# A change to a kernel

A Trainium2 kernel in raw Bass. Each change is traced through the code before it is run; then its result is given, and at the end why.

## The inputs

From the reference program:

~~~python
kernel_name = 'mk_conv_seq_d2_conv_nchw128_r2_482877'
~~~

The reference program's inputs, by name, type and shape:

~~~text
x: float32 [8, 64, 64, 64]
L0_conv_k_td: float32 [9, 64, 64]
L0_conv_k_dt: float32 [9, 64, 64]
L0_conv_k_lr: float32 [9, 64, 64]
L0_conv_k_rl: float32 [9, 64, 64]
L1_conv_gn1_w: float32 [64]
L1_conv_gn1_b: float32 [64]
L1_conv_w_qkv: float32 [384, 64]
L1_conv_w_out: float32 [64, 128]
L1_conv_gn2_w: float32 [64]
L1_conv_gn2_b: float32 [64]
~~~

## The kernel

This version passes the check below. Parts that the changes do not touch are left out, as marked.

~~~python
import numpy as np
import concourse.bass as bass
from concourse import mybir
from contextlib import ExitStack
F32 = mybir.dt.float32
F16 = mybir.dt.float16
ALU = mybir.AluOpType
ACT = mybir.ActivationFunctionType
B, C, H, W = 8, 64, 64, 64
KW = 9
P = 2 * C
J = W // 2
HALO = 2
TAPS = 2 * HALO + 1
ROW = B * J
STEPS = H - 1
GROUPS = 2
GB = B // GROUPS
SLOTS = 3
LOW_SCALE = 256.0
PROJ_SCALE = 2.0
BODY = 9
LONG_BODY = 21
RAW_ROWS = 7
RAW_SLOTS = 3
RAW_FIRST = 2
RAW_B = RAW_ROWS * W + 2
assert H == W and STEPS % BODY == 0 and LONG_BODY == RAW_ROWS * RAW_SLOTS and STEPS % LONG_BODY == 0
HEADS, DH = 4, 32
assert HEADS * DH == P
NW = W * J
CHUNK = 512
NCHUNK = NW // CHUNK
UNITS = 2 * NCHUNK
KBANKS = NW // 2 // P
EPS_GN, EPS_ATTN = 1e-5, 1e-6
SUBS = 4
SUB = CHUNK // SUBS
HALVES = slice(0, J // 2), slice(J // 2, J)
BLOCKS = STEPS // BODY
TAP_ORDER = (HALO, 0, 1, 3, 4)
def columns(d):
    off = d - HALO
    return slice(max(0, -off), J - max(0, off)), slice(max(0, off), J + min(0, off))
def constants():
    p = np.arange(P)
    head = p // DH
    group = (p % C) // 2
    row = np.arange(SUBS * DH)
    places = SUBS * head[:, None] + (row // DH)[None, :] == (row % DH)[None, :]
    return np.concatenate([np.eye(P), head[:, None] == head[None, :], (group[:, None] == group[None, :]) / 4.0,
                           places], axis=1).astype(np.float32)
def build(nc, x, k_td, k_dt, k_lr, k_rl, gn1_w, gn1_b, w_qkv, w_out, gn2_w, gn2_b, consts, out):
    with ExitStack() as ctx:
        def sb(name, shape, dt=F32):
            return ctx.enter_context(nc.sbuf_tensor(name, shape, dt))
        def sem(name):
            return ctx.enter_context(nc.semaphore(name))
# ... lines 59 to 65 left out
        split = parts[:, :].rearrange("p (r k n) -> p r k n", r=2, k=2)
        rows_h = sb("rows_h", [P, H, B, J])
        cols_w = sb("cols_w", [P, W * B * J])
        bank = [ctx.enter_context(nc.psum_tensor(f"bank{n}", [P, 512], F32)) for n in range(8)]
        conv = ((bank[0], bank[4], bank[6]), (bank[1], bank[5], bank[7]))
        key_ps, tok_ps, acc_ps, query_ps, small_ps, out_ps = bank[0:2], bank[2], bank[3], bank[4:6], bank[6], bank[7]
# ... lines 72 to 74 left out
        cols = cols_w[:, :].rearrange("p (w b j) -> p w b j", w=W, b=B)
# ... lines 76 to 81 left out
        yn = sb("yn", [P, 2, NW])
        wts = yn[:, :, :].rearrange("p r n -> p (r n)")[:, 0:4 * TAPS * P].rearrange("p (s t n) -> p s t n", s=4, t=TAPS)
        tok = sb("tok", [P, 2, 512])
        kp = sb("kp", [P, 4, 512])
        ex = sb("ex", [P, 4, 512])
        fin = sb("fin", [P, J, W])
        fin_last = flat_h[:, 2 * UNITS * CHUNK:2 * UNITS * CHUNK + J * W].rearrange("p (j w) -> p j w", j=J)
        cst = sb("cst", [P, 3 * P + SUBS * DH])
        ident, same_head, group_mean, head_of = (cst[:, 0:P], cst[:, P:2 * P], cst[:, 2 * P:3 * P],
                                                 cst[:, 3 * P:3 * P + SUBS * DH])
# ... lines 92 to 96 left out
        half = sb("half", [P, B])
# ... lines 98 to 100 left out
        w_two_high = sb("w_two_high", [P, 2, P], F16)
        w_two_low = sb("w_two_low", [P, 2, P], F16)
        ident_16 = sb("ident_16", [P, P], F16)
        w_v = sb("w_v", [P, P])
        w_o = sb("w_o", [P, C])
        norm = sb("norm", [P, 4])
        stats = tok[:, :, :].rearrange("p r n -> p (r n)")[:, 0:B * (2 * BLOCKS - 1) * 6]\
            .rearrange("p (b s k) -> p b s k", b=B, s=2 * BLOCKS - 1)
        agg = sb("agg", [P, B, 2])
        dev = sb("dev", [P, B])
        spread = sb("spread", [P, B])
        scale1 = sb("scale1", [P, B])
        bias1 = sb("bias1", [P, 1])
        shift1 = sb("shift1", [P, B])
# ... lines 115 to 139 left out
        saved = sem("saved")
        stored = sem("stored")
        consts_loaded, norm_loaded, proj_loaded = sem("consts_loaded"), sem("norm_loaded"), sem("proj_loaded")
        wt_done, wt_ready = sem("wt_done"), sem("wt_ready")
        stat_ready, stat_done = sem("stat_ready"), sem("stat_done")
        chain = sem("chain")
        high_part, low_part = sem("high_part"), sem("low_part")
        first_yn, first_high, first_low = sem("first_yn"), sem("first_high"), sem("first_low")
        yn_ready, tok_done, tok_ready = sem("yn_ready"), sem("tok_done"), sem("tok_ready")
        key_done, key_exp, kp_ready, acc_used = sem("key_done"), sem("key_exp"), sem("kp_ready"), sem("acc_used")
        query_done, query_exp, qp_ready = sem("query_done"), sem("query_exp"), sem("qp_ready")
        acc_read, small_done, small_read = sem("acc_read"), sem("small_done"), sem("small_read")
        recip_ready, normed, norm2 = sem("recip_ready"), sem("normed"), sem("norm2")
        bounced = sem("bounced")
        passed = sem("passed")
        var_ready, scale_ready = sem("var_ready"), sem("scale_ready")
# ... lines 156 to 159 left out
        def at_least(eng, s, n):
            if not isinstance(n, int) or n > 0:
                eng.wait_ge(s, n)
        def settled(eng):
            eng.sem_inc(passed, 1)
        def load_weights(eng, s, k):
            for pi, po, tap, pair in ((0, 0, 0, 0), (1, 1, 0, 0), (1, 0, 1, 0), (0, 1, 1, 1)):
                n = TAPS - tap
                eng.dma_start(wts[pi * C:(pi + 1) * C, s, pair:pair + n, po * C:(po + 1) * C],
                              k[tap:KW:2, :, :].rearrange("t i o -> i t o")).then_inc(wts_loaded[s], 16)
        def split_weights(eng, k):
            eng.wait_ge(wts_loaded[k], 64)
            eng.wait_ge(blanked, 1)
            eng.tensor_copy(w_high[:, k], wts[:, k]).then_inc(w_high_ready[k], 1)
            eng.wait_ge(w_high_ready[k], 1)
            eng.tensor_tensor(wts[:, k], wts[:, k], w_high[:, k], ALU.subtract).then_inc(w_high_ready[k], 1)
            eng.wait_ge(w_high_ready[k], 2)
            eng.tensor_scalar(w_low[:, k], wts[:, k], LOW_SCALE, None, ALU.mult).then_inc(w_low_ready[k], 1)
        def small_step(b, n):
            if isinstance(b, int):
                return n + 1 if b == 1 else 6 * b - 8 + (n - 3 if b == B + 1 else n + 1)
            return b * 6 + (n - 7)
        def chunk_of(i):
            return slice(i * CHUNK, (i + 1) * CHUNK)
        def has_next(b, cur):
            return cur and not (isinstance(b, int) and b == B - 1)
        def low_of(eng, b, par):
            at_least(eng, high_part, b + 1)
            eng.tensor_tensor(split[:, par, 1], yn[:, par], split[:, par, 0], ALU.subtract).then_inc(low_part, 1)
        def batches(eng, body):
            for b in (0, 1):
                body(b, b % 2, True, b >= 1, False)
            with eng.Fori(0, (B - 4) // 2) as n:
                for i in range(2):
                    body(n * 2 + (2 + i), i, True, True, True)
            for b in (B - 2, B - 1):
                body(b, b % 2, True, True, True)
            body(B, 0, False, True, True)
            body(B + 1, 1, False, False, True)
        def one_head(m, h):
            src = bounce[m, SUBS * h:SUBS * (h + 1), :]
            return bass.AP(tensor=src.tensor, offset=src.offset, ap=[[0, DH], [DH * SUB, UNITS // 2], [1, CHUNK]])
        bounce = nc.dram_tensor("bounce", (2, P, SUB), F32).ap()
# ... lines 203 to 207 left out
            def load_raw(n, first, last, loaded):
                s, h0 = n % RAW_SLOTS, 1 + n * RAW_ROWS
                for half in range(2):
                    at = 1 - half
                    sp.dma_start(raw[half * C:(half + 1) * C, s, :, at + first * W:at + last * W],
                                 x[:, :, h0 + first:h0 + last, :].rearrange("b c h w -> c b (h w)")).then_inc(loaded, 16)
# ... lines 214 to 233 left out
            def broadcast(c, m):
                at_least(sp, recip_ready, 2 * c + m + 1)
                settled(sp)
                at_least(sp, recip_sent[m], 64 * c)
                settled(sp)
                sp.dma_start(bounce[m], recip[:, m, :]).then_inc(bounced, 16)
                at_least(sp, bounced, 16 * (2 * c + m + 1))
                settled(sp)
                at_least(sp, normed, UNITS * c)
                for h in range(HEADS):
                    sp.dma_start(recip_b[h * DH:(h + 1) * DH, 4 * m:4 * m + 4, :], one_head(m, h))\
                      .then_inc(recip_sent[m], 16)
            def store(c, rows, fin=fin):
                for d in range(2):
                    dst = out[bass.ds(c, 1), :, :, :] if not isinstance(c, int) else out[c:c + 1]
                    dst = dst.rearrange("o c (j d) w -> d (o c) j w", d=2)[d]
                    sp.dma_start(dst[:, rows, :], fin[d * C:(d + 1) * C, rows, :]).then_inc(stored, 16)
# ... lines 251 to 275 left out
        def _(pool):
# ... lines 277 to 279 left out
            nc.gpsimd.memset(row_of_ones[:], 1.0)
            nc.gpsimd.memset(first_rows[:], 0.0).then_inc(cleared, 1)
            pool.wait_ge(cleared, 1)
            for d in range(2):
                nc.gpsimd.memset(first_rows[d * C:d * C + 1, :], 1.0).then_inc(cleared, 1)
            pool.wait_ge(cleared, 3)
            nc.gpsimd.memset(minus_one[:], -1.0)
            nc.gpsimd.memset(part[:], 1.0 / DH)
            nc.gpsimd.memset(half[:], -0.5).then_inc(zeroed, 1)
            for k in range(1, 4):
                split_weights(pool, k)
            pool.wait_ge(var_ready, 1)
            nc.gpsimd.tensor_tensor(scale1[:, :], dev[:, :], half[:, :], ALU.pow).then_inc(scale_ready, 1)
            pool.wait_ge(scale_ready, 1)
            nc.gpsimd.tensor_scalar(scale1[:, :], scale1[:, :], norm[:, 0:1], 1.0 / PROJ_SCALE, ALU.mult,
                                    ALU.mult).then_inc(scale_ready, 1)
            def normalise_units(b, par, m):
                at_least(pool, recip_sent[m], 64 * b)
                for u in range(4 * m, 4 * m + 4):
                    nc.gpsimd.tensor_tensor(qp[:, 1 - par, u, :], qp[:, 1 - par, u, :], recip_b[:, u, :],
                                            ALU.mult).then_inc(normed, 1)
            def iteration(b, par, cur, prev, pp):
                if cur and prev:
                    normalise_units(b, par, 0)
                if pp:
                    at_least(pool, small_read, small_step(b, 5))
                    nc.gpsimd.tensor_tensor(scale2[:, par:par + 1], dev2[:, 1:2], half[:, 0:1], ALU.pow)\
                        .then_inc(scale_ready, 1)
                    at_least(pool, scale_ready, 2 * b - 1)
                    settled(pool)
                    nc.gpsimd.tensor_scalar(scale2[:, par:par + 1], scale2[:, par:par + 1], norm[:, 2:3], None,
                                            ALU.mult).then_inc(scale_ready, 1)
                    at_least(pool, scale_ready, 2 * b)
                    settled(pool)
                    nc.gpsimd.tensor_scalar(shift2[:, par:par + 1], dev2[:, 3:4], scale2[:, par:par + 1],
                                            norm[:, 3:4], ALU.mult, ALU.add).then_inc(affine_ready, 1)
                if cur and prev:
                    normalise_units(b, par, 1)
                if pp and prev:
                    at_least(pool, affine_done, b - 1)
                    at_least(pool, stored, b * 32 - 63)
                    nc.gpsimd.tensor_tensor(
                        fin[:, :, :].rearrange("p j w -> p w j"),
                        proj[:, par, :].rearrange("p (w j) -> p w j", j=J),
                        cols[:, :, bass.ds(b - 2, 1), :].rearrange("p w o j -> p w (o j)"), ALU.add)\
                        .then_inc(fin_ready, 1)
            batches(pool, iteration)
        @block.tensor
        def _(pe):
            for k in range(4):
                rows = (1, 64, 128, 191)[k]
                pe.wait_ge(w_high_ready[k], 1)
                with pe.Fori(0, STEPS - BODY + 1, BODY) as s:
                    for u in range(BODY):
                        for g in range(GROUPS):
                            pe.wait_ge(high_ready[g], s + (rows + u))
                            for part_n, (rows_16, ready, w) in enumerate(
# ... lines 337 to 339 left out
                                if ready is not None:
                                    pe.wait_ge(ready[g], s + (rows + u))
                                for d in TAP_ORDER:
                                    to, of = columns(d)
                                    last = nc.tensor.matmul(conv_rows[g][u % SLOTS][:, :, to], w[:, k, d, :],
                                                            rows_16[:, u % SLOTS, g * GB:(g + 1) * GB, of],
                                                            start=part_n == 0 and d == HALO,
                                                            stop=part_n == 2 and d == TAP_ORDER[-1])
                            last.then_inc(conv_done[g], 1)
            pe.wait_ge(zeroed, 1)
            pe.wait_ge(consts_loaded, 16)
            pe.wait_ge(proj_loaded, 48)
            for n in range(3):
                nc.tensor.transpose(tok_ps[:, n * P:(n + 1) * P], wl[:, n].rearrange("p d c -> p (d c)"), ident)
            nc.tensor.transpose(acc_ps[:, 0:C], wol[:, :], cst[0:C, 0:C]).then_inc(wt_done, 1)
            for n, v in enumerate((agg[:, :, 0], spread[:, :])):
                pe.wait_ge(stat_ready, n + 1)
                nc.tensor.matmul(small_ps[:, n * B:(n + 1) * B], group_mean, v, start=True, stop=True)\
                    .then_inc(stat_done, 1)
            def token_major(b, par, i):
                first = isinstance(b, int) and b == 0
                if first and i == 0:
                    pe.wait_ge(wt_ready, 2)
                if first and i < NCHUNK - 1:
                    pe.wait_ge(first_low, i + 1)
                elif first or i == 0:
                    at_least(pe, low_part, b + 1)
                at_least(pe, tok_ready, 4 * b + i)
                for n in range(4):
                    at = (4 * i + n) * P
                    for k in range(2):
                        t = nc.tensor.matmul(tok_ps[:, n * P:(n + 1) * P], split[:, par, k, at:at + P],
                                             ident_16[:, :], start=n == k == 0, stop=k == 1, skip_group_check=True)
                t.then_inc(tok_done, 1)
            def keys(b, par, i):
                at_least(pe, kp_ready, KBANKS * b + 2 * i)
                for d in range(2):
                    nc.tensor.matmul(key_ps[d][:, :], first_rows[rows_of[d], :], row_of_ones[rows_of[d], :],
                                     start=True, stop=False)
                for n in range(4):
                    at = (4 * i + n) * P
                    for k, w in ((0, w_two_high), (0, w_two_low), (1, w_two_high)):
                        for d in range(2):
                            last = nc.tensor.matmul(key_ps[d][:, n * P:(n + 1) * P], split[rows_of[d], par, k, at:at + P],
                                                    w[rows_of[d], 1], start=False, stop=n == 3 and k == 1)
                            if n == 3 and k == 1:
                                last.then_inc(key_done, 1)
            def queries(b, par, i):
                at_least(pe, qp_ready, UNITS * b + 2 * i)
                for d in range(2):
                    nc.tensor.matmul(query_ps[d][:, :], first_rows[rows_of[d], :], row_of_ones[rows_of[d], :],
                                     start=True, stop=False)
                for k, w in ((0, w_two_high), (0, w_two_low), (1, w_two_high)):
                    for d in range(2):
                        last = nc.tensor.matmul(query_ps[d][:, :], w[rows_of[d], 0],
                                                split[rows_of[d], par, k, i * CHUNK:(i + 1) * CHUNK],
                                                start=False, stop=k == 1)
                        if k == 1:
                            last.then_inc(query_done, 1)
# ... lines 399 to 413 left out
            def small(b, n, prev):
                at_least(pe, small_read, small_step(b, n) - 1)
                if n == 0 or not prev and n == 4:
                    at_least(pe, proj_read, NCHUNK * (b - 2) + 2)
                if n == 0:
                    at_least(pe, acc_read, b)
                    for d in range(2):
                        nc.tensor.matmul(small_ps[:, 0:P], acc_s[:, d * P:(d + 1) * P], part[:, :],
                                         start=d == 0, stop=d == 1)
                    last = nc.tensor.matmul(small_ps[:, P:2 * P], w_v[:, :], acc_g[:, :], start=True, stop=True)
                if n == 2:
                    last = nc.tensor.matmul(small_ps[:, 0:C], kv[:, :], w_o[:, :], start=True, stop=True)
                if n >= 4:
                    at_least(pe, stat_ready, 2 * (b - 2) + n - 1)
                    last = nc.tensor.matmul(small_ps[:, 0:1], group_mean, agg2[:, 0:1] if n == 4 else dev2[:, 2:3],
                                            start=True, stop=True)
                last.then_inc(small_done, 1)
            def denominators(b, par, m):
                at_least(pe, small_read, small_step(b, 2 * m + 1) - 1)
                at_least(pe, qp_ready, UNITS * (b - 1) + 4 * m + 4)
                for s in range(SUBS):
                    for u in range(4):
                        last = nc.tensor.matmul(small_ps[DH * u:DH * (u + 1), 0:SUB], den_w[:, s * DH:(s + 1) * DH],
                                                qp[:, 1 - par, 4 * m + u, s * SUB:(s + 1) * SUB],
                                                start=s == 0, stop=s == SUBS - 1)
                last.then_inc(small_done, 1)
            def output(c, cpar, i):
                at_least(pe, proj_read, NCHUNK * c + (0, 0, 1, 3)[i])
                if isinstance(c, int) and c == B - 1:
                    pe.wait_ge(normed_last, 2 * i + 2)
                else:
                    at_least(pe, normed, UNITS * c + 2 * i + 2)
                for d in range(2):
                    last = nc.tensor.matmul(proj_ps[i][d * C:(d + 1) * C, :], mix[:, :],
                                            qp[:, cpar, 2 * i + d, :], start=True, stop=True)
                last.then_inc(proj_done, 1)
            def iteration(b, par, cur, prev, pp):
                for i in range(4):
                    if cur:
                        token_major(b, par, i)
                        keys(b, par, i)
                    if i == 0 and pp:
                        output(b - 2, par, 2)
                    if i < 2 and prev:
                        small(b, 2 * i, prev)
                    if cur and i == 3:
                        gather(b, 2)
                    if cur:
                        queries(b, par, i)
                    if i == 0 and pp:
                        output(b - 2, par, 3)
                    if cur and i in (1, 2):
                        gather(b, i - 1)
                    if i < 2 and prev:
                        denominators(b, par, i)
                    if i == 2 and pp:
                        small(b, 4, prev)
                    if i == 3 and pp:
                        small(b, 5, prev)
                    if i == 3 and prev:
                        at_least(pe, small_read, small_step(b, 2))
                        output(b - 1, 1 - par, 0)
                    if cur and i == 3:
                        gather(b, 3)
                    if i == 3 and prev:
                        at_least(pe, small_read, small_step(b, 5 if pp else 3))
                        output(b - 1, 1 - par, 1)
            batches(pe, iteration)
        @block.vector
        def _(dve):
            def row_low_part(slot, g, rows):
                gb = slice(g * GB, (g + 1) * GB)
                dve.wait_ge(row_ready[g], rows)
                nc.vector.tensor_tensor(low[:, slot, gb, :], state[:, slot, gb, :],
                                        high[:, slot, gb, :], ALU.subtract).then_inc(low_ready[g], 1)
            def start(g, rows, src):
                gb = slice(g * GB, (g + 1) * GB)
                nc.vector.tensor_copy(high[:, 0, gb, :], src).then_inc(high_ready[g], 1)
                nc.vector.tensor_copy(state[:, 0, gb, :], src).then_inc(row_ready[g], 1)
                row_low_part(0, g, rows)
            def step(u, g, rows, add, beside):
                slot = (u + 1) % SLOTS
                gb = slice(g * GB, (g + 1) * GB)
                for to, ready in ((high[:, slot, gb, :], high_ready), (state[:, slot, gb, :], row_ready)):
                    nc.vector.scalar_tensor_tensor(
                        out=to, in0=conv[g][u % SLOTS][:, 0:GB * J].rearrange("p (b j) -> p b j", b=GB), scalar=0.0, in1=add,
                        op0=ALU.max, op1=ALU.add).then_inc(ready[g], 1)
                beside(g)
                row_low_part(slot, g, rows)
# ... lines 503 to 508 left out
            for k in range(4):
# ... lines 510 to 517 left out
                def steps(n, stat=None):
                    s = n * body
                    down = n * -body + (H - 2)
                    for u in range(body):
                        if k == 0 and u % RAW_ROWS == 0:
                            dve.wait_ge(raw_loaded[u // RAW_ROWS], n * 32 + 32)
                        if k == 0 and u == RAW_FIRST:
                            dve.wait_ge(rest_loaded, n * 32 + 32)
                        dve.wait_ge(saved, s + max(save + u - 2, (1, 0, 0, 190)[k]))
                        for g in range(GROUPS):
                            gb = slice(g * GB, (g + 1) * GB)
# ... lines 529 to 542 left out
                else:
                    steps(0)
                    with dve.Fori(1, BLOCKS) as n:
                        def stat(b, g):
                            first, count = ((0, BODY // 2), (BODY // 2, BODY - BODY // 2))[g]
                            nc.vector.bn_stats(stats[:, b, bass.ds(n * 2 + (g - 2), 1), :].rearrange("p o s -> p (o s)"),
                                               cols[:, bass.ds(n * -BODY + (W + first), count), b, :])
                        steps(n, stat)
            def link(ins, count):
                ins.then_inc(chain, 1)
                dve.wait_ge(chain, count)
            dve.wait_ge(saved, 254)
            dve.wait_ge(norm_loaded, 16 * 8)
            nc.vector.tensor_scalar(bias1[:, :], norm[:, 1:2], 1.0 / PROJ_SCALE, None, ALU.mult)
            for b in range(B):
                last = nc.vector.bn_stats(stats[:, b, 2 * BLOCKS - 2, :], cols[:, 0:W - (BLOCKS - 1) * BODY, b, :])
            link(last, 1)
            for b in range(B):
                last = nc.vector.bn_aggr(agg[:, b, :], stats[:, b, :, :].rearrange("p n s -> p (n s)"))
            last.then_inc(stat_ready, 1)
            dve.wait_ge(wt_ready, 1)
            nc.vector.tensor_tensor(w_two_low[:, :, :], w_two[:, :, :], w_two_high[:, :, :], ALU.subtract)\
                .then_inc(wt_ready, 1)
            dve.wait_ge(stat_ready, 1)
            dve.wait_ge(stat_done, 1)
            mean1, var1 = small_ps[:, 0:B], small_ps[:, B:2 * B]
            link(nc.vector.scalar_tensor_tensor(out=dev[:, :], in0=mean1, scalar=-1.0, in1=agg[:, :, 0],
                                                op0=ALU.mult, op1=ALU.add), 2)
            link(nc.vector.tensor_tensor(dev[:, :], dev[:, :], dev[:, :], ALU.mult), 3)
            nc.vector.tensor_tensor(spread[:, :], dev[:, :], agg[:, :, 1], ALU.add).then_inc(stat_ready, 1)
            dve.wait_ge(stat_done, 2)
            nc.vector.tensor_scalar(dev[:, :], var1, EPS_GN, None, ALU.add).then_inc(var_ready, 1)
            dve.wait_ge(scale_ready, 2)
            link(nc.vector.scalar_tensor_tensor(out=shift1[:, :], in0=mean1, scalar=-1.0, in1=scale1[:, :],
                                                op0=ALU.mult, op1=ALU.mult), 4)
            link(nc.vector.tensor_scalar(shift1[:, :], shift1[:, :], bias1[:, :], None, ALU.add), 5)
            def normalise(b, par):
                at_least(dve, query_done, UNITS * (b - 1))
                one = lambda v: v[:, bass.ds(b, 1)]
                nc.vector.tensor_scalar(yn[:, par, :].rearrange("p (w j) -> p w j", j=J),
                                        cols[:, :, bass.ds(b, 1), :].rearrange("p w o j -> p w (o j)"),
                                        one(scale1), one(shift1), ALU.mult, ALU.add).then_inc(yn_ready, 1)
            def keys(b, i):
                for m in (2 * i, 2 * i + 1):
                    at_least(dve, key_exp, KBANKS * b + m + 1)
                    at_least(dve, acc_used, 4 * b + m // 2 - 1)
                    nc.vector.scalar_tensor_tensor(out=kp[:, m % 4, :], in0=ex[:, m % 2, :], scalar=1.0,
                                                   in1=key_ps[m % 2][:, :], op0=ALU.min, op1=ALU.max)\
                        .then_inc(kp_ready, 1)
            def queries(b, par, i):
                for u in (2 * i, 2 * i + 1):
                    at_least(dve, query_exp, UNITS * b + u + 1)
                    at_least(dve, proj_done, NCHUNK * (b - 2) + i + 1)
                    nc.vector.scalar_tensor_tensor(out=qp[:, par, u, :], in0=ex[:, 2 + u % 2, :], scalar=1.0,
                                                   in1=query_ps[u % 2][:, :], op0=ALU.min, op1=ALU.max)\
                        .then_inc(qp_ready, 1)
            def small(b, n):
                at_least(dve, small_done, small_step(b, n))
                if n == 0:
                    nc.vector.tensor_tensor(den_w[:, :], small_ps[:, 0:P], head_of, ALU.mult)
                    nc.vector.tensor_tensor(kv[:, :], small_ps[:, P:2 * P], same_head, ALU.mult).then_inc(small_read, 1)
                if n == 2:
                    nc.vector.tensor_copy(mix[:, :], small_ps[:, 0:C]).then_inc(small_read, 1)
                if n == 4:
                    at_least(dve, affine_ready, b - 1)
                    mean2 = small_ps[:, 0:1]
                    nc.vector.tensor_scalar(dev2[:, 3:4], mean2, -1.0, None, ALU.mult)
                    nc.vector.scalar_tensor_tensor(out=dev2[:, 0:1], in0=mean2, scalar=-1.0, in1=agg2[:, 0:1],
                                                   op0=ALU.mult, op1=ALU.add).then_inc(small_read, 1)
                    at_least(dve, small_read, small_step(b, n))
                    nc.vector.tensor_scalar(dev2[:, 2:3], dev2[:, 0:1], dev2[:, 0:1], agg2[:, 1:2],
                                            ALU.mult, ALU.add).then_inc(stat_ready, 1)
                if n == 5:
                    nc.vector.tensor_scalar(dev2[:, 1:2], small_ps[:, 0:1], EPS_GN, None, ALU.add)\
                        .then_inc(small_read, 1)
                if n in (1, 3):
                    m = n // 2
                    at_least(dve, recip_ready, 2 * (b - 1) + m)
                    nc.vector.tensor_scalar(den[:, :], small_ps[:, 0:SUB], EPS_ATTN, None, ALU.add).then_inc(small_read, 1)
                    at_least(dve, small_read, small_step(b, n))
                    at_least(dve, bounced, 16 * (2 * (b - 2) + m + 1))
                    nc.vector.reciprocal(recip[:, m, :], den[:, :]).then_inc(recip_ready, 1)
            def output_stats(b, par, prev):
                for i in range(NCHUNK):
                    if i == 0 or not prev:
                        at_least(dve, proj_read, NCHUNK * (b - 1) if prev else NCHUNK * (b - 2) + i + 1)
                    last = nc.vector.bn_stats(stats2[:, i, :], proj[:, par, i * CHUNK:(i + 1) * CHUNK])
                last.then_inc(norm2, 1)
                at_least(dve, norm2, b - 1)
                settled(dve)
                nc.vector.bn_aggr(agg2[:, :], stats2[:, :, :].rearrange("p n s -> p (n s)")).then_inc(stat_ready, 1)
            def iteration(b, par, cur, prev, pp):
                for i in range(4):
                    if i == 3 and pp:
                        small(b, 4)
                    if cur:
                        keys(b, i)
                    if i < 2 and prev:
                        small(b, 2 * i)
                    if i == 3 and pp:
                        small(b, 5)
                    if cur:
                        queries(b, par, i)
                    if i < 2 and prev:
                        small(b, 2 * i + 1)
                    if i == 1 and pp:
                        output_stats(b, par, prev)
                    if i == 0 and has_next(b, cur):
                        normalise(b + 1, 1 - par)
                    if i == 2 and has_next(b, cur):
                        low_of(dve, b + 1, 1 - par)
                if prev and not cur:
                    last_normalised(b, par)
                if pp and not prev:
                    last_residual(b, par)
            def last_normalised(b, par):
                for u in range(UNITS):
                    if u % 4 == 0:
                        dve.wait_ge(recip_sent[u // 4], 64 * b)
                    nc.vector.tensor_tensor(qp[:, 1 - par, u, :], qp[:, 1 - par, u, :], recip_b[:, u, :],
                                            ALU.mult).then_inc(normed_last, 1)
            def last_residual(b, par):
                for h, rows in enumerate(HALVES):
                    dve.wait_ge(affine_done, b - 1 + h)
                    nc.vector.tensor_tensor(
                        fin_last[:, rows, :].rearrange("p j w -> p w j"),
                        proj[:, par, :].rearrange("p (w j) -> p w j", j=J)[:, :, rows],
                        cols[:, :, b - 2, rows], ALU.add).then_inc(fin_ready, 1)
            for i in range(NCHUNK):
                w = slice(i * CHUNK // J, (i + 1) * CHUNK // J)
                nc.vector.tensor_scalar(yn[:, 0, i * CHUNK:(i + 1) * CHUNK].rearrange("p (w j) -> p w j", j=J),
                                        cols[:, w, 0, :], scale1[:, 0:1], shift1[:, 0:1], ALU.mult, ALU.add)\
                    .then_inc(yn_ready if i == NCHUNK - 1 else first_yn, 1)
                n = chunk_of(i)
                if i == NCHUNK - 1:
                    dve.wait_ge(high_part, 1)
                else:
                    dve.wait_ge(first_high, i + 1)
                nc.vector.tensor_tensor(split[:, 0, 1, n], yn[:, 0, n], split[:, 0, 0, n],
                                        ALU.subtract).then_inc(low_part if i == NCHUNK - 1 else first_low, 1)
            batches(dve, iteration)
        @block.scalar
        def _(act):
            load_weights(act, 0, k_td)
            def down(slot, n, between=lambda: None):
                for g in range(GROUPS):
                    gb = slice(g * GB, (g + 1) * GB)
                    act.wait_ge(high_ready[g], n)
                    act.activation(high_down[:, slot, gb, :], high[:, slot, gb, :], ACT.Copy,
                                   scale=1.0 / LOW_SCALE).then_inc(down_ready[g], 1)
                    if g == 0:
                        between()
                for g in range(GROUPS):
                    act.wait_ge(row_ready[g], n)
            def save(slot, to):
                act.activation(to, state[:, slot, :, :], ACT.Copy).then_inc(saved, 1)
            def scatter(pw, u, n=0):
                ph, jh = u % 2, n * -3 + (H // 2 - 1 - (u + 1) // 2)
                dst = cols_w[ph * C:(ph + 1) * C, :].rearrange("p (w two b j) -> p w two b j", two=2, b=B, j=J)
                dst = dst[:, :, pw, :, bass.ds(jh, 1)].rearrange("p w b o -> p (o b) w")
                s = act.activation(dst, state[pw * C:(pw + 1) * C, (u + 1) % SLOTS, :, :], ACT.Copy)
                if pw == 1:
                    s.then_inc(saved, 1)
            down(0, 1)
            save(0, rows_h[:, 0])
# ... lines 708 to 729 left out
            act.activation(w_two_high[:, :, :].rearrange("p q n -> p (q n)"), tok_ps[:, 0:2 * P], ACT.Copy,
                           scale=PROJ_SCALE)
            act.activation(w_v[:, :], tok_ps[:, 2 * P:3 * P], ACT.Copy, scale=PROJ_SCALE)
            act.activation(ident_16[:, :], ident, ACT.Copy)
            act.activation(w_o[:, :], acc_ps[:, 0:C], ACT.Copy).then_inc(wt_ready, 1)
            def high_of(b, par):
                at_least(act, yn_ready, b + 1)
                act.activation(split[:, par, 0], yn[:, par], ACT.Copy).then_inc(high_part, 1)
            def tokens(b, i):
                at_least(act, tok_done, 4 * b + i + 1)
                at_least(act, acc_used, 4 * b + i - 1)
                act.activation(tok[:, i % 2, :], tok_ps[:, :], ACT.Copy).then_inc(tok_ready, 1)
            def gathered(b):
                at_least(act, acc_used, 4 * b)
                at_least(act, small_read, small_step(b, 0) - 1)
                act.activation(acc_g[:, :], acc_ps[:, 0:P], ACT.Copy)
                act.activation(acc_s[:, :], acc_ps[:, P:3 * P], ACT.Copy).then_inc(acc_read, 1)
            def collect(c, cpar, chunks):
                for i in chunks:
                    at_least(act, proj_done, NCHUNK * c + i + 1)
                    if i == 0:
                        at_least(act, fin_ready, c)
                    act.activation(proj[:, cpar, i * CHUNK:(i + 1) * CHUNK], proj_ps[i][:, :], ACT.Copy)\
                       .then_inc(proj_read, 1)
            def iteration(b, par, cur, prev, pp):
                for i in range(4):
                    if i == 0 and prev:
                        gathered(b)
                    if cur:
                        tokens(b, i)
                        for m in (2 * i, 2 * i + 1):
                            at_least(act, key_done, KBANKS * b + m + 1)
                            at_least(act, kp_ready, KBANKS * b + m - 1)
                            act.activation(ex[:, m % 2, :], key_ps[m % 2][:, :], ACT.Exp, bias=minus_one[:, :])\
                               .then_inc(key_exp, 1)
                    if i == 0 and pp:
                        collect(b - 2, par, (2,))
                    if cur:
                        for u in (2 * i, 2 * i + 1):
                            at_least(act, query_done, UNITS * b + u + 1)
                            at_least(act, qp_ready, UNITS * b + u - 1)
                            act.activation(ex[:, 2 + u % 2, :], query_ps[u % 2][:, :], ACT.Exp, bias=minus_one[:, :])\
                               .then_inc(query_exp, 1)
                    if i == 0 and pp:
                        collect(b - 2, par, (3,))
                    if i == 1 and has_next(b, cur):
                        high_of(b + 1, 1 - par)
                if cur and prev:
                    collect(b - 1, 1 - par, (0, 1))
                if pp:
                    at_least(act, affine_ready, b)
                    for rows in (slice(0, J),) if prev else HALVES:
                        part_o = proj[:, par, :].rearrange("p (w j) -> p w j", j=J)[:, :, rows]
                        act.activation(part_o, part_o, ACT.Identity, bias=shift2[:, par:par + 1],
                                       scale=scale2[:, par:par + 1]).then_inc(affine_done, 1)
                if prev and not cur:
                    collect(b - 1, 1 - par, (0, 1))
            for i in range(NCHUNK):
                act.wait_ge(*((yn_ready, 1) if i == NCHUNK - 1 else (first_yn, i + 1)))
                act.activation(split[:, 0, 0, chunk_of(i)], yn[:, 0, chunk_of(i)], ACT.Copy)\
                   .then_inc(high_part if i == NCHUNK - 1 else first_high, 1)
            batches(act, iteration)
_INS = ["x", "L0_conv_k_td", "L0_conv_k_dt", "L0_conv_k_lr", "L0_conv_k_rl", "L1_conv_gn1_w", "L1_conv_gn1_b",
        "L1_conv_w_qkv", "L1_conv_w_out", "L1_conv_gn2_w", "L1_conv_gn2_b"]
def kernel(**inputs):
    import concourse.bacc as bacc
    from concourse.bass_utils import run_bass_kernel_spmd
    nc = bacc.Bacc("TRN2", target_bir_lowering=False, num_devices=1)
    arrays = {name: np.ascontiguousarray(inputs[name]) for name in _INS}
    arrays["consts"] = constants()
    args = [nc.dram_tensor(name, a.shape, mybir.dt.from_np(a.dtype), kind="ExternalInput").ap()
            for name, a in arrays.items()]
    args.append(nc.dram_tensor("out", (B, C, H, W), F32, kind="ExternalOutput").ap())
    build(nc, *args)
    r = run_bass_kernel_spmd(nc, [arrays], core_ids=[0])
    return r.results[0]["out"]
~~~

## The check

Each version is built for the chip and then run in the instruction-level simulator with its race detector on. The run must end, and the outputs must be finite and agree with the reference within bounds. A version can fail by a data race, a semaphore race, a deadlock, NaN or inf, wrong values, a read of memory that it has not written, or a refusal by the build. The simulator fills memory that was never written with NaN and refuses most reads of bytes that still belong to an earlier tile. The race detector takes semaphore waits and drains, with what follows from them, as order. Queue order serves between TensorE's matmuls and transposes, except in the row-tile case below; on another engine it does not order a compute instruction's write after an earlier compute instruction's read, whatever the distance. It also counts as data races, when nothing orders them, two engines on one PSUM bank and 32-partition quadrant, reads included; two matmuls from different row tiles of one tiling mode into one bank and quadrant; and two Pool instructions in which different Q7 cores both read or both write the same 16 partitions, the cores being counted from each operand's start partition. A wait on an engine's compute instruction covers its earlier compute instructions. Most reads of SBUF or PSUM bytes last written under another tensor's name are refused, padding included.

## Change 1, to the kernel above

~~~diff
--- before.py
+++ after.py
@@ -38,6 +38,7 @@
 SUB = CHUNK // SUBS
 HALVES = slice(0, J // 2), slice(J // 2, J)
 BLOCKS = STEPS // BODY
+FIRST, REST = slice(0, 1), slice(1, B)
 TAP_ORDER = (HALO, 0, 1, 3, 4)
 def columns(d):
     off = d - HALO
@@ -143,8 +144,11 @@
         wt_done, wt_ready = sem("wt_done"), sem("wt_ready")
         stat_ready, stat_done = sem("stat_ready"), sem("stat_done")
         chain = sem("chain")
+        shift_ready, rest_stat_ready, rest_stat_done = sem("shift_ready"), sem("rest_stat_ready"), sem("rest_stat_done")
+        rest_var_ready, rest_scale_ready, rest_shift_ready = (sem("rest_var_ready"), sem("rest_scale_ready"),
+                                                              sem("rest_shift_ready"))
         high_part, low_part = sem("high_part"), sem("low_part")
-        first_yn, first_high, first_low = sem("first_yn"), sem("first_high"), sem("first_low")
+        first_high, first_low = sem("first_high"), sem("first_low")
         yn_ready, tok_done, tok_ready = sem("yn_ready"), sem("tok_done"), sem("tok_ready")
         key_done, key_exp, kp_ready, acc_used = sem("key_done"), sem("key_exp"), sem("kp_ready"), sem("acc_used")
         query_done, query_exp, qp_ready = sem("query_done"), sem("query_exp"), sem("qp_ready")
@@ -288,11 +292,14 @@
             nc.gpsimd.memset(half[:], -0.5).then_inc(zeroed, 1)
             for k in range(1, 4):
                 split_weights(pool, k)
-            pool.wait_ge(var_ready, 1)
-            nc.gpsimd.tensor_tensor(scale1[:, :], dev[:, :], half[:, :], ALU.pow).then_inc(scale_ready, 1)
-            pool.wait_ge(scale_ready, 1)
-            nc.gpsimd.tensor_scalar(scale1[:, :], scale1[:, :], norm[:, 0:1], 1.0 / PROJ_SCALE, ALU.mult,
-                                    ALU.mult).then_inc(scale_ready, 1)
+            def scale_of(images, var, ready):
+                pool.wait_ge(var, 1)
+                nc.gpsimd.tensor_tensor(scale1[:, images], dev[:, images], half[:, images], ALU.pow).then_inc(ready, 1)
+                pool.wait_ge(ready, 1)
+                nc.gpsimd.tensor_scalar(scale1[:, images], scale1[:, images], norm[:, 0:1], 1.0 / PROJ_SCALE, ALU.mult,
+                                        ALU.mult).then_inc(ready, 1)
+            scale_of(FIRST, var_ready, scale_ready)
+            scale_of(REST, rest_var_ready, rest_scale_ready)
             def normalise_units(b, par, m):
                 at_least(pool, recip_sent[m], 64 * b)
                 for u in range(4 * m, 4 * m + 4):
@@ -352,10 +359,12 @@
             for n in range(3):
                 nc.tensor.transpose(tok_ps[:, n * P:(n + 1) * P], wl[:, n].rearrange("p d c -> p (d c)"), ident)
             nc.tensor.transpose(acc_ps[:, 0:C], wol[:, :], cst[0:C, 0:C]).then_inc(wt_done, 1)
-            for n, v in enumerate((agg[:, :, 0], spread[:, :])):
-                pe.wait_ge(stat_ready, n + 1)
-                nc.tensor.matmul(small_ps[:, n * B:(n + 1) * B], group_mean, v, start=True, stop=True)\
-                    .then_inc(stat_done, 1)
+            def image_mean(n, images, ready, done):
+                pe.wait_ge(ready, n + 1)
+                nc.tensor.matmul(small_ps[:, n * B + images.start:n * B + images.stop], group_mean,
+                                 (agg[:, images, 0], spread[:, images])[n], start=True, stop=True).then_inc(done, 1)
+            for n in range(2):
+                image_mean(n, FIRST, stat_ready, stat_done)
             def token_major(b, par, i):
                 first = isinstance(b, int) and b == 0
                 if first and i == 0:
@@ -452,6 +461,8 @@
                     if cur:
                         token_major(b, par, i)
                         keys(b, par, i)
+                    if i in (1, 2) and not prev and cur:
+                        image_mean(i - 1, REST, rest_stat_ready, rest_stat_done)
                     if i == 0 and pp:
                         output(b - 2, par, 2)
                     if i < 2 and prev:
@@ -551,31 +562,40 @@
             def link(ins, count):
                 ins.then_inc(chain, 1)
                 dve.wait_ge(chain, count)
-            dve.wait_ge(saved, 254)
+            def last_stats(b):
+                return nc.vector.bn_stats(stats[:, b, 2 * BLOCKS - 2, :], cols[:, 0:W - (BLOCKS - 1) * BODY, b, :])
+            def aggregate(b):
+                return nc.vector.bn_aggr(agg[:, b, :], stats[:, b, :, :].rearrange("p n s -> p (n s)"))
+            mean1, var1 = small_ps[:, 0:B], small_ps[:, B:2 * B]
+            def spread_of(images, at):
+                link(nc.vector.scalar_tensor_tensor(out=dev[:, images], in0=mean1[:, images], scalar=-1.0,
+                                                    in1=agg[:, images, 0], op0=ALU.mult, op1=ALU.add), at)
+                link(nc.vector.tensor_tensor(dev[:, images], dev[:, images], dev[:, images], ALU.mult), at + 1)
+                return nc.vector.tensor_tensor(spread[:, images], dev[:, images], agg[:, images, 1], ALU.add)
+            def variance_of(images):
+                return nc.vector.tensor_scalar(dev[:, images], var1[:, images], EPS_GN, None, ALU.add)
+            def shift_of(images, at):
+                link(nc.vector.scalar_tensor_tensor(out=shift1[:, images], in0=mean1[:, images], scalar=-1.0,
+                                                    in1=scale1[:, images], op0=ALU.mult, op1=ALU.mult), at)
+                return nc.vector.tensor_scalar(shift1[:, images], shift1[:, images], bias1[:, :], None, ALU.add)
             dve.wait_ge(norm_loaded, 16 * 8)
             nc.vector.tensor_scalar(bias1[:, :], norm[:, 1:2], 1.0 / PROJ_SCALE, None, ALU.mult)
-            for b in range(B):
-                last = nc.vector.bn_stats(stats[:, b, 2 * BLOCKS - 2, :], cols[:, 0:W - (BLOCKS - 1) * BODY, b, :])
-            link(last, 1)
-            for b in range(B):
-                last = nc.vector.bn_aggr(agg[:, b, :], stats[:, b, :, :].rearrange("p n s -> p (n s)"))
-            last.then_inc(stat_ready, 1)
+            dve.wait_ge(saved, 254)
+            link(last_stats(0), 1)
+            aggregate(0).then_inc(stat_ready, 1)
+            last_stats(1)
+            dve.wait_ge(stat_done, 1)
+            spread_of(FIRST, 2).then_inc(stat_ready, 1)
             dve.wait_ge(wt_ready, 1)
             nc.vector.tensor_tensor(w_two_low[:, :, :], w_two[:, :, :], w_two_high[:, :, :], ALU.subtract)\
                 .then_inc(wt_ready, 1)
-            dve.wait_ge(stat_ready, 1)
-            dve.wait_ge(stat_done, 1)
-            mean1, var1 = small_ps[:, 0:B], small_ps[:, B:2 * B]
-            link(nc.vector.scalar_tensor_tensor(out=dev[:, :], in0=mean1, scalar=-1.0, in1=agg[:, :, 0],
-                                                op0=ALU.mult, op1=ALU.add), 2)
-            link(nc.vector.tensor_tensor(dev[:, :], dev[:, :], dev[:, :], ALU.mult), 3)
-            nc.vector.tensor_tensor(spread[:, :], dev[:, :], agg[:, :, 1], ALU.add).then_inc(stat_ready, 1)
             dve.wait_ge(stat_done, 2)
-            nc.vector.tensor_scalar(dev[:, :], var1, EPS_GN, None, ALU.add).then_inc(var_ready, 1)
+            variance_of(FIRST).then_inc(var_ready, 1)
+            for b in (2, 3):
+                last_stats(b)
             dve.wait_ge(scale_ready, 2)
-            link(nc.vector.scalar_tensor_tensor(out=shift1[:, :], in0=mean1, scalar=-1.0, in1=scale1[:, :],
-                                                op0=ALU.mult, op1=ALU.mult), 4)
-            link(nc.vector.tensor_scalar(shift1[:, :], shift1[:, :], bias1[:, :], None, ALU.add), 5)
+            shift_of(FIRST, 4).then_inc(shift_ready, 1)
+            dve.wait_ge(shift_ready, 1)
             def normalise(b, par):
                 at_least(dve, query_done, UNITS * (b - 1))
                 one = lambda v: v[:, bass.ds(b, 1)]
@@ -631,25 +651,49 @@
                 at_least(dve, norm2, b - 1)
                 settled(dve)
                 nc.vector.bn_aggr(agg2[:, :], stats2[:, :, :].rearrange("p n s -> p (n s)")).then_inc(stat_ready, 1)
+            def rest_of_norm(i):
+                if i == 0:
+                    for b in range(4, B):
+                        last = last_stats(b)
+                    link(last, 5)
+                    for b in range(1, B):
+                        last = aggregate(b)
+                    last.then_inc(rest_stat_ready, 1)
+                if i == 1:
+                    dve.wait_ge(rest_stat_ready, 1)
+                    dve.wait_ge(rest_stat_done, 1)
+                    spread_of(REST, 6).then_inc(rest_stat_ready, 1)
+                if i == 2:
+                    dve.wait_ge(rest_stat_done, 2)
+                    variance_of(REST).then_inc(rest_var_ready, 1)
             def iteration(b, par, cur, prev, pp):
                 for i in range(4):
                     if i == 3 and pp:
                         small(b, 4)
                     if cur:
                         keys(b, i)
+                    if cur and not prev:
+                        rest_of_norm(i)
                     if i < 2 and prev:
                         small(b, 2 * i)
                     if i == 3 and pp:
                         small(b, 5)
+                    if i == 3 and cur and not prev:
+                        dve.wait_ge(yn_ready, NCHUNK + 1)
+                        low_of(dve, b + 1, 1 - par)
                     if cur:
                         queries(b, par, i)
                     if i < 2 and prev:
                         small(b, 2 * i + 1)
                     if i == 1 and pp:
                         output_stats(b, par, prev)
-                    if i == 0 and has_next(b, cur):
+                    if i == 2 and cur and not prev:
+                        dve.wait_ge(rest_scale_ready, 2)
+                        shift_of(REST, 8).then_inc(rest_shift_ready, 1)
+                        dve.wait_ge(rest_shift_ready, 1)
+                    if i == (0 if prev else 2) and has_next(b, cur):
                         normalise(b + 1, 1 - par)
-                    if i == 2 and has_next(b, cur):
+                    if i == 2 and has_next(b, cur) and prev:
                         low_of(dve, b + 1, 1 - par)
                 if prev and not cur:
                     last_normalised(b, par)
@@ -672,8 +716,9 @@
                 w = slice(i * CHUNK // J, (i + 1) * CHUNK // J)
                 nc.vector.tensor_scalar(yn[:, 0, i * CHUNK:(i + 1) * CHUNK].rearrange("p (w j) -> p w j", j=J),
                                         cols[:, w, 0, :], scale1[:, 0:1], shift1[:, 0:1], ALU.mult, ALU.add)\
-                    .then_inc(yn_ready if i == NCHUNK - 1 else first_yn, 1)
+                    .then_inc(yn_ready, 1)
                 n = chunk_of(i)
+                dve.wait_ge(yn_ready, i + 1)
                 if i == NCHUNK - 1:
                     dve.wait_ge(high_part, 1)
                 else:
@@ -733,8 +778,12 @@
             act.activation(ident_16[:, :], ident, ACT.Copy)
             act.activation(w_o[:, :], acc_ps[:, 0:C], ACT.Copy).then_inc(wt_ready, 1)
             def high_of(b, par):
-                at_least(act, yn_ready, b + 1)
+                at_least(act, yn_ready, b + NCHUNK)
                 act.activation(split[:, par, 0], yn[:, par], ACT.Copy).then_inc(high_part, 1)
+            def high_of_cols(b, par, n, ready):
+                w = slice(n.start // J, n.stop // J)
+                act.activation(split[:, par, 0, n].rearrange("p (w j) -> p w j", j=J), cols[:, w, b, :], ACT.Identity,
+                               bias=shift1[:, b:b + 1], scale=scale1[:, b:b + 1]).then_inc(ready, 1)
             def tokens(b, i):
                 at_least(act, tok_done, 4 * b + i + 1)
                 at_least(act, acc_used, 4 * b + i - 1)
@@ -772,7 +821,10 @@
                                .then_inc(query_exp, 1)
                     if i == 0 and pp:
                         collect(b - 2, par, (3,))
-                    if i == 1 and has_next(b, cur):
+                    if i == 2 and cur and not prev:
+                        act.wait_ge(rest_shift_ready, 1)
+                        high_of_cols(1, 1, slice(0, NW), high_part)
+                    if i == 1 and has_next(b, cur) and prev:
                         high_of(b + 1, 1 - par)
                 if cur and prev:
                     collect(b - 1, 1 - par, (0, 1))
@@ -784,10 +836,9 @@
                                        scale=scale2[:, par:par + 1]).then_inc(affine_done, 1)
                 if prev and not cur:
                     collect(b - 1, 1 - par, (0, 1))
+            act.wait_ge(shift_ready, 1)
             for i in range(NCHUNK):
-                act.wait_ge(*((yn_ready, 1) if i == NCHUNK - 1 else (first_yn, i + 1)))
-                act.activation(split[:, 0, 0, chunk_of(i)], yn[:, 0, chunk_of(i)], ACT.Copy)\
-                   .then_inc(high_part if i == NCHUNK - 1 else first_high, 1)
+                high_of_cols(0, 0, chunk_of(i), high_part if i == NCHUNK - 1 else first_high)
             batches(act, iteration)
 _INS = ["x", "L0_conv_k_td", "L0_conv_k_dt", "L0_conv_k_lr", "L0_conv_k_rl", "L1_conv_gn1_w", "L1_conv_gn1_b",
         "L1_conv_w_qkv", "L1_conv_w_out", "L1_conv_gn2_w", "L1_conv_gn2_b"]
~~~

### Trace

1. Hunks in order.
 - Constants: `FIRST` = image 0, `REST` = images 1 to 7.
 - Semaphores: `shift_ready` and five `rest_*` are added; `first_yn` goes.
 - Pool: `scale_of` for FIRST, then REST, on columns of `scale1`, `dev`, `half`.
 - PE setup: `image_mean` for FIRST into `small_ps` columns 0 and 8.
 - PE iteration: `image_mean(i - 1, REST, ...)` at i = 1, 2 of batch 0, into columns 1:8 and 9:16.
 - DVE setup: statistics chain for image 0; `last_stats` for images 0, 1, 2, 3.
 - DVE `rest_of_norm`: the other `last_stats`, `aggregate`, spread and variance, moved into batch 0; normalise and low part of image 1 move to i = 2 and 3.
 - DVE first loop: `yn_ready` counts all four chunks.
 - ACT: `high_of` threshold becomes b + 4; `high_of_cols` reads `cols`, `scale1`, `shift1`; new wait on `shift_ready`.

2. Link counts on `chain`. Setup: `link(last_stats(0), 1)`, `spread_of(FIRST, 2)` uses 2 and 3, `shift_of(FIRST, 4)` uses 4. Batch 0: `link(last, 5)`, `spread_of(REST, 6)` uses 6 and 7, `shift_of(REST, 8)` uses 8. These are consecutive, and all are DVE increments each waited on before the next, so the sequence closes.

3. `yn_ready` counts. The first loop gives 1 to 4, with `dve.wait_ge(yn_ready, i + 1)` before each low subtraction. `normalise(1)` gives 5, matching `dve.wait_ge(yn_ready, NCHUNK + 1)`. `normalise(2)` gives 6, matching `high_of(2)` at b + NCHUNK = 6; image 7 gives 11 = 7 + 4. `high_part` is 1 after image 0 and 2 after `high_of_cols(1, 1, ...)`, matching `low_of` with b = 1. Counts agree.

4. Does Pool read settled `dev`? FIRST: `variance_of(FIRST).then_inc(var_ready, 1)`, then `pool.wait_ge(var, 1)`; the multiply waits `ready` at 1. REST repeats this on its own semaphores and disjoint columns 1:8. DVE waits `rest_scale_ready` at 2 before `shift_of(REST, 8)`. The operands are SBUF and not PSUM, as Pool requires. Closed.

5. Could batch 0 deadlock? DVE i = 0: `keys(0, 0)` gives `kp_ready` 2, then `rest_of_norm(0)` gives `rest_stat_ready` 1. PE i = 1 passes `keys` at `kp_ready` 2, then `image_mean(0, REST)`. DVE i = 1: `keys(0, 1)` gives `kp_ready` 4, then it waits `rest_stat_done` 1, which PE posts before its i = 1 queries. PE i = 2 passes `kp_ready` 4 and waits `rest_stat_ready` 2, posted by the spread. DVE i = 2 waits `rest_stat_done` 2, posts the variance, and runs queries for u = 4, 5; ACT issues those exps before its own wait on `rest_shift_ready`. DVE then shifts, so ACT continues to i = 3. The gather waits are left out, so they are not judged; no cycle shows in the printed lines.

6. `small_ps`, bank 6. Can PE write while DVE reads the bank? `image_mean(0, REST)` waits `rest_stat_ready` 1, after DVE's FIRST reads. `image_mean(1, REST)` waits 2, posted after the spread, past the `mean1` reads. The later read in `shift_of(REST, 8)` precedes `rest_shift_ready`; ACT waits it before `gathered(1)`, and PE's `small(1, 0)` waits `acc_read` 1. The start flag clears bits and not data, as the Trainium skill's PSUM page has it, so the columns of `mean1` survive the second matmul. Closed.

7. ACT's new reads. `scale1` column 0 is posted by Pool at `scale_ready` 2 and waited on by DVE before `shift_of(FIRST, 4).then_inc(shift_ready, 1)`; ACT waits `shift_ready`. `cols` is final after the `saved` 254 wait on DVE. For image 1, `rest_shift_ready` does the same job. The bias and scale are `[P, 1]` pointer operands, which ACTIVATE takes. Closed.

8. Where do the moved statistics live? `stats = tok[:, :, :]...[:, 0:B * (2 * BLOCKS - 1) * 6]`. BLOCKS = 63 / 9 = 7, so there are 13 records of 6 floats, 78 columns per image, and 8 × 78 = 624 columns of the 1024 in `tok`. Image b has columns 78b to 78b + 77: image 1 is 78 to 155, image 5 is 390 to 467, image 6 is 468 to 545, image 7 is 546 to 623. No hunk moves `stats`. Formerly every `bn_aggr` preceded the token pipeline. Now images 1 to 7 are aggregated at i = 0 of batch 0. Who else touches `tok` by then?

9. ACT's `tokens(0, 0)` writes `tok[:, 0, :]`, columns 0 to 511, after `tok_done` 1. On ACT it precedes the exps that post `key_exp`. DVE's `keys(0, 0)` waits `key_exp` 1 and 2, then `rest_of_norm(0)` runs. So `aggregate(1)` reads columns 78 to 155 after they were replaced by tokens. That pair is ordered, but the content is wrong: the records of images 1 to 5 and most of 6 are token data, except the final records of images 4 and 5, just rewritten. This is the same tensor name and the bytes are written, so no refusal arises.

10. Next, `tokens(0, 1)` writes `tok[:, 1, :]`, columns 512 to 1023. Its waits are `tok_done` 2 and `acc_used` 0. Is either behind DVE's `rest_of_norm(0)`? PE reaches the second `tok_done` after `token_major(0, 0)`, `keys(0, 0)` (`kp_ready` 0), `queries(0, 0)` (`qp_ready` 0) and `token_major(0, 1)` (`first_low` 2, `tok_ready` 1). `image_mean(0, REST)`, the first PE wait on `rest_stat_ready`, stands after `token_major(0, 1)`, and gathers begin only at i = 1 after it. On ACT, the i = 0 exps wait `kp_ready` for -1 and 0, `qp_ready` for -1 and 0, and `key_done` and `query_done` from PE. None depends on DVE past the first loop.

11. On DVE, after `keys(0, 0)`, `last_stats(6)` writes 540 to 545 and `last_stats(7)` writes 618 to 623; `aggregate(6)` and `aggregate(7)` read up to 623. The last DVE wait on ACT before them is `key_exp` 2, earlier than `tokens(0, 1)`. The reverse wait is absent too. The ACT write of columns 512 to 623 and these DVE writes and reads have no order in either direction. The Trainium skill's overview calls unsynchronised concurrent access a real hazard, since engines run independently.

12. The remaining place is PE gathers reading `tok`. Those of i = 1 come after PE's wait on `rest_stat_ready` 1, so they follow DVE's stat writes, but `last_stats(4)` has put 384 to 389 into token chunk 0: corrupt values, yet ordered.

13. Weighing: two faults share one cause, statistics left in `tok` past the first token write. The missing order between `tokens(0, 1)` and `rest_of_norm(0)` holds on every schedule, and a race detector meets it in batch 0, long before outputs are compared. The wrong normalisation of images 1 to 7 would show at the comparison, if not earlier as NaN. The forecast is a data race on SBUF `tok`, with wrong values behind it.

Verdict before the run: it fails with a data race (chance of passing: 2 in 100).

### Result

The version failed with a data race.

~~~text
RaceCondition: Single-core race (core 0)
WRITE(tok) without proper synchronization with prior op WRITE(tok) which is DVE instruction #1651, but this WRITE is only synchronized with DVE instructions through #1642.
Prior Instruction I-6042 : DVE BNStats out=[dt.float32@tok_set+540:[[1024, 128], [1, 6]]] in=[dt.float32@cols_w_set+192:[[16384, 128], [256, 10], [1, 32]]] 
Current Instruction I-7407 : ACT Activation wait:S[tok_done]>=2 out=[dt.float32@tok_set+512:[[1024, 128], [1, 512]]] in=[dt.float32@bank2_set:[[512, 128], [1, 512]], 0, 1, 0] func=ActivationFunctionType.Copy  update:S[tok_ready]++1
~~~

## Trying a fix

Steps 8 to 11 of the trace already found this fault. The prior write is DVE's `last_stats(6)`, six floats from `tok` column 540; the current one is ACT's `tokens(0, 1)`, 512 floats from 512, waiting only for `tok_done` 2. ACT's order reaches DVE #1642, short of #1651. The statistics need bytes that stay untouched until `rest_of_norm` has aggregated them; an added wait would not save records lost to `tokens(0, 0)`.

~~~diff
--- before.py
+++ after.py
@@ -106,5 +106,5 @@
         w_o = sb("w_o", [P, C])
         norm = sb("norm", [P, 4])
-        stats = tok[:, :, :].rearrange("p r n -> p (r n)")[:, 0:B * (2 * BLOCKS - 1) * 6]\
+        stats = fin[:, :, :].rearrange("p j w -> p (j w)")[:, 0:B * (2 * BLOCKS - 1) * 6]\
             .rearrange("p (b s k) -> p b s k", b=B, s=2 * BLOCKS - 1)
         agg = sb("agg", [P, B, 2])
~~~

`fin` holds 2048 floats against 624 needed, so no space is added. Its first printed write is Pool's residual of batch 2, behind `small_read` 10, which DVE posts long after the last `bn_aggr`. Both the race and the lost records in `tok` then go. The chain, `yn_ready` and `high_part` counts close. The risk is a left-out line that also uses `fin` during the convolutions, or another fault that the race hid. Chance of passing: 85 in 100.

The patched version passed the check.

The pass confirms that 624 columns of `fin` stay free until the last statistics are read, in left-out lines too. The patched version was not run on a chip. The patch cures the fault: `stats` and the tokens no longer share bytes, and no wait was added. It gives up no part of the change, and the printed lines show no second place to mend. No run tested a single hunk alone.

## Why change 1 failed

The rule is the check's: accesses by two engines to the same bytes, at least one of them a write, need an order between them that semaphore waits or drains give, directly or through another engine. The Trainium skill's overview says the same of the chip, whose engines run independently. Before the change, `stat_ready` 1 came after every read of `stats` and ahead of the token pipeline. A chip would be harmed: even in the favourable order, `tokens(0, 0)` has already overwritten records that `aggregate(1)` reads.

The trace in hindsight. The forecast was right. Steps 8 to 11 decided it and hold: the `tok` alias, the count of columns, the absent order; the message names the very pair of step 11. Step 5 set the gather waits aside as left out; the patched version passes with them unchanged, which settles that doubt for the simulator. The overwritten records of step 9 and the overwritten tokens of step 12 were reported by no run of the failing version; the patched version has neither, since `stats` no longer shares bytes with `tok`. Step 13 is too wide in naming images 1 to 7: the records of image 7, columns 546 to 623, lie beyond `tokens(0, 0)`, so they are lost only if `tokens(0, 1)` lands before `aggregate(7)` reads them.

To carry over. When a change delays reads or writes of a scratch view, find which tensor it aliases and list the other accesses to those bytes that the delayed ones may now meet: writes, and for a delayed write also reads. For each, find what orders it and check that the order still leaves the right data there.
